# First version of a two-layer relational graph convolution with pre-layernorm, in raw Bass with hand-placed semaphores on all five engines

A Trainium2 kernel in raw Bass, reviewed for correctness before it was run.

## The reference

~~~python
import numpy as np
import jax
import jax.numpy as jnp
def _softmax(x, axis=-1):
    return jax.nn.softmax(x, axis=axis)
def _gelu(x):
    return jax.nn.gelu(x, approximate=True)
def _silu(x):
    return jax.nn.silu(x)
def _sigmoid(x):
    return jax.nn.sigmoid(x)
def _layernorm(x, axis=-1, eps=1e-05):
    m = jnp.mean(x, axis=axis, keepdims=True)
    v = jnp.var(x, axis=axis, keepdims=True)
    return (x - m) / jnp.sqrt(v + eps)
def _scatter_add(tgt, idx, src, axis=0):
    return tgt.at[idx].add(src)
def _segment_sum(src, seg, n):
    return jax.ops.segment_sum(src, seg, n)
kernel_name = 'mk_gnn_preln_d1_gnn_r32_b35723'
def setup_inputs(seed: int=0):
    np.random.seed(seed)
    _w = jnp.asarray
    def _rec_inputs():
        import jax
        import jax.numpy as jnp
        _gk = jax.random.key(seed)
        x = -0.0006008 + 1.001 * jax.random.normal(jax.random.fold_in(_gk, 1), (3125, 128), jnp.float32)
        src = jax.random.randint(jax.random.fold_in(_gk, 2), (50000,), 0, 3125, jnp.int32)
        dst = jax.random.randint(jax.random.fold_in(_gk, 3), (50000,), 0, 3125, jnp.int32)
        _o = jnp.argsort(dst, stable=True)
        src = src[_o]
        dst = dst[_o]
        edge_type_4 = jax.random.randint(jax.random.fold_in(_gk, 12), (50000,), 0, 4, jnp.int32)
        edge_weight = jax.random.uniform(jax.random.fold_in(_gk, 13), (50000,), jnp.float32, 0.0, 0.999996)
        return (x, src, dst, edge_type_4, edge_weight)
    x, src, dst, edge_type_4, edge_weight = _rec_inputs()
    def _L0_gnn_setup():
        import jax, jax.numpy as jnp
        import numpy as np
        NUM_RELATIONS = 4
        N_NODES = 625
        N_EDGES = 10000
        F_IN = 128
        HID = 128
        EMB = 128
        def _rgcn_conv(x, src, dst, edge_type, edge_weight, W, root, bias):
            xj = x[src]
            m = jnp.zeros((xj.shape[0], W.shape[2]), dtype=x.dtype)
            for r in range(W.shape[0]):
                mask = (edge_type == r).astype(x.dtype)[:, None]
                m = m + mask * (xj @ W[r])
            m = m * edge_weight[:, None]
            out = jax.ops.segment_sum(m, dst, num_segments=x.shape[0])
            return out + x @ root + bias
        key = jax.random.key(seed)
        ks = jax.random.split(key, 10)
        return {'x': jax.random.normal(ks[0], (N_NODES, F_IN), dtype=jnp.float32), 'edge_index': jax.random.randint(ks[1], (2, N_EDGES), 0, N_NODES, dtype=jnp.int64 if jax.config.jax_enable_x64 else jnp.int32).astype(jnp.int32), 'edge_type': jax.random.randint(ks[2], (N_EDGES,), 0, NUM_RELATIONS).astype(jnp.int32), 'edge_weight': jax.random.uniform(ks[3], (N_EDGES,), dtype=jnp.float32), 'W1': jax.random.normal(ks[4], (NUM_RELATIONS, F_IN, HID), dtype=jnp.float32) * 0.05, 'root1': jax.random.normal(ks[5], (F_IN, HID), dtype=jnp.float32) * 0.05, 'b1': jax.random.normal(ks[6], (HID,), dtype=jnp.float32) * 0.05, 'W2': jax.random.normal(ks[7], (NUM_RELATIONS, HID, EMB), dtype=jnp.float32) * 0.05, 'root2': jax.random.normal(ks[8], (HID, EMB), dtype=jnp.float32) * 0.05, 'b2': jax.random.normal(ks[9], (EMB,), dtype=jnp.float32) * 0.05}
    _L0_gnn_all = _L0_gnn_setup()
    _L0_gnn_in = {k: v for k, v in _L0_gnn_all.items() if k in ('W1', 'root1', 'b1', 'W2', 'root2', 'b2')}
    del _L0_gnn_all
    return {'x': x, 'src': src, 'dst': dst, 'edge_type_4': edge_type_4, 'edge_weight': edge_weight, 'L0_gnn_W1': _L0_gnn_in['W1'], 'L0_gnn_root1': _L0_gnn_in['root1'], 'L0_gnn_b1': _L0_gnn_in['b1'], 'L0_gnn_W2': _L0_gnn_in['W2'], 'L0_gnn_root2': _L0_gnn_in['root2'], 'L0_gnn_b2': _L0_gnn_in['b2']}
def reference(x, src, dst, edge_type_4, edge_weight, L0_gnn_W1, L0_gnn_root1, L0_gnn_b1, L0_gnn_W2, L0_gnn_root2, L0_gnn_b2):
    import jax
    import jax.numpy as jnp
    def _L0_gnn_ref(x, edge_index, edge_type, edge_weight, W1, root1, b1, W2, root2, b2):
        import jax, jax.numpy as jnp
        import numpy as np
        NUM_RELATIONS = 4
        N_NODES = 625
        N_EDGES = 10000
        F_IN = 128
        HID = 128
        EMB = 128
        def _rgcn_conv(x, src, dst, edge_type, edge_weight, W, root, bias):
            xj = x[src]
            m = jnp.zeros((xj.shape[0], W.shape[2]), dtype=x.dtype)
            for r in range(W.shape[0]):
                mask = (edge_type == r).astype(x.dtype)[:, None]
                m = m + mask * (xj @ W[r])
            m = m * edge_weight[:, None]
            out = jax.ops.segment_sum(m, dst, num_segments=x.shape[0])
            return out + x @ root + bias
        src, dst = (edge_index[0], edge_index[1])
        ew = (edge_weight - edge_weight.min()) / (edge_weight.max() - edge_weight.min() + 1e-08)
        h = jax.nn.relu(_rgcn_conv(x, src, dst, edge_type, ew, W1, root1, b1))
        h = _rgcn_conv(h, src, dst, edge_type, ew, W2, root2, b2)
        return h
    edge_index = jnp.stack([src, dst])
    h = jnp.maximum(_layernorm(x, axis=-1), 0.0)
    x = x + _L0_gnn_ref(h, edge_index, edge_type_4, edge_weight, L0_gnn_W1, L0_gnn_root1, L0_gnn_b1, L0_gnn_W2, L0_gnn_root2, L0_gnn_b2)
    return x
_drawn_inputs = setup_inputs
def setup_inputs(seed=0):
    import zlib
    import numpy as np
    out = dict(_drawn_inputs(seed))
    spreads = {}
    factors = {}
    for name, (base, spread) in spreads.items():
        noise = np.random.default_rng([zlib.crc32(name.encode()), seed]).standard_normal(out[name].shape)
        drawn = base * np.exp(spread * noise) if base else spread * noise
        out[name] = jnp.asarray(drawn.astype(out[name].dtype))
    for name, factor in factors.items():
        out[name] = (out[name] * factor).astype(out[name].dtype)
    return out
~~~

## The kernel

A first version; none has passed the check yet.

The kernel computes relu(layernorm(x)), runs two weighted relational graph convolutions, and adds the residual. Each layer first writes a DRAM table holding every node's product with all four relation matrices. It then gathers one row per edge and reduces groups of 512 destination-sorted edges into a 64-node window, using a weighted selection matrix on TensorE. Edges that fall outside the window take a separate guarded path. Evacuation of the 512-column product is shared between VectorE and ScalarE, and four-slot rings with per-slot semaphores keep the DMAs and engines overlapped.

~~~python
import concourse.bass as bass
from concourse import mybir
from contextlib import ExitStack
P = 128
N_NODES = 3125
N_EDGES = 50000
F = 128
R = 4
BLOCKS = -(-N_NODES // P)
NODES = BLOCKS * P
GROUP = 4
TILES = -(-N_EDGES // (P * GROUP)) * GROUP
GROUPS = TILES // GROUP
WINDOW = 64
SLOTS = 4
def gnn_kernel(nc, x_rows, x_cols, src, dst, group_base, edge_type, edge_weight,
               W1, root1, b1, W2, root2, b2, out_cols):
    fp32 = mybir.dt.float32
    i32 = mybir.dt.int32
    ALU = mybir.AluOpType
    ACT = mybir.ActivationFunctionType
    AX = mybir.AxisListType
    ds = bass.ds
    ctx = ExitStack()
    with ctx:
        def sb(name, shape, dt=fp32):
            return ctx.enter_context(nc.sbuf_tensor(name, shape, dt))
        def ps(name, shape):
            return ctx.enter_context(nc.psum_tensor(name, shape, fp32))
        def sem(name):
            return ctx.enter_context(nc.semaphore(name))
        table = [nc.dram_tensor(f"message_rows{l}", [NODES * R, F], fp32, kind="Internal").ap() for l in range(2)]
        x_sb = sb("x_sb", [P, BLOCKS * F])
        xT_sb = sb("xT_sb", [P, NODES])
        W_sb = [sb(f"W_sb{l}", [P, R * F]) for l in range(2)]
        root_sb = [sb(f"root_sb{l}", [P, F]) for l in range(2)]
        b_sb = [sb(f"b_sb{l}", [P, 1]) for l in range(2)]
        src_sb = sb("src_sb", [P, TILES], i32)
        type_sb = sb("type_sb", [P, TILES], i32)
        dst_sb = sb("dst_sb", [P, TILES], i32)
        base_sb = sb("base_sb", [P, GROUPS], i32)
        ew_sb = sb("ew_sb", [P, TILES])
        row_index = sb("row_index", [P, TILES], i32)
        weight = sb("weight", [P, TILES])
        rel = sb("rel", [P, TILES])
        inside = sb("inside", [P, TILES])
        stray_dst = sb("stray_dst", [P, TILES])
        extremes = sb("extremes", [P, 3])
        extremes_all = sb("extremes_all", [P, 3])
        stray_flag = sb("stray_flag", [P, 1], i32)
        inv_range = sb("inv_range", [P, 2])
        stats = sb("stats", [P, BLOCKS, 6])
        moments = sb("moments", [P, BLOCKS, 2])
        rstd = sb("rstd", [P, BLOCKS])
        shift = sb("shift", [P, BLOCKS])
        eps = sb("eps", [P, 1])
        columns = sb("columns", [P, P])
        identity = sb("identity", [P, P])
        h_rows = sb("h_rows", [P, SLOTS, F])
        h_cols = sb("h_cols", [P, SLOTS, P])
        y_stage = sb("y_stage", [P, SLOTS, R * F])
        sums = [sb(f"sums{l}", [P, NODES]) for l in range(2)]
        select = sb("select", [P, TILES * WINDOW])
        gathered = sb("gathered", [P, SLOTS, GROUP, F])
        stray_select = sb("stray_select", [P, P])
        stray_rel = sb("stray_rel", [P, 1])
        slot_index = sb("slot_index", [P, SLOTS, GROUP], i32)
        stray_index = sb("stray_index", [P, 1], i32)
        y_ps = [ps(f"y_ps{k}", [P, R * F]) for k in range(2)]
        t_ps = [ps(f"t_ps{k}", [P, 512]) for k in range(2)]
        r_ps = [ps(f"r_ps{k}", [P, 512]) for k in range(2)]
        win_ps = [ps(f"win_ps{k}", [P, 512]) for k in range(2)]
        x_loaded = [sem(f"x_loaded{c}") for c in range(5)]
        edges_loaded = sem("edges_loaded")
        params_loaded = sem("params_loaded")
        xT_loaded = sem("xT_loaded")
        constants_ready = sem("constants_ready")
        identity_ready = sem("identity_ready")
        dve_step = sem("dve_step")
        moments_ready = sem("moments_ready")
        rstd_ready = sem("rstd_ready")
        norm_ready = sem("norm_ready")
        extremes_ready = sem("extremes_ready")
        extremes_reduced = sem("extremes_reduced")
        weights_scaled = sem("weights_scaled")
        weights_ready = sem("weights_ready")
        index_ready = sem("index_ready")
        flag_ready = sem("flag_ready")
        h_rows_ready = sem("h_rows_ready")
        transposed = sem("transposed")
        h_cols_ready = [sem(f"h_cols_ready{l}") for l in range(2)]
        y_multiplied = [sem(f"y_multiplied{l}") for l in range(2)]
        y_left_dve = [sem(f"y_left_dve{l}") for l in range(2)]
        y_left_act = [sem(f"y_left_act{l}") for l in range(2)]
        root_added = [sem(f"root_added{l}") for l in range(2)]
        y_stored = [[sem(f"y_stored{l}_{s}") for s in range(SLOTS)] for l in range(2)]
        rows_gathered = [[sem(f"rows_gathered{l}_{s}") for s in range(SLOTS)] for l in range(2)]
        slot_indexed = [sem(f"slot_indexed{l}") for l in range(2)]
        select_ready = sem("select_ready")
        stray_indexed = sem("stray_indexed")
        stray_moved = sem("stray_moved")
        window_summed = [sem(f"window_summed{l}") for l in range(2)]
        window_added = [sem(f"window_added{l}") for l in range(2)]
        stray_gathered = sem("stray_gathered")
        stray_selected = sem("stray_selected")
        stray_summed = sem("stray_summed")
        stray_added = sem("stray_added")
        layer_done = [sem(f"layer_done{l}") for l in range(2)]
        out_stored = sem("out_stored")
        LAPS = BLOCKS // SLOTS - 1
        def over_blocks(eng, step):
            for b in range(SLOTS):
                step(b, b, 0)
            with eng.Fori(1, LAPS) as lap:
                for s in range(SLOTS):
                    step(lap * SLOTS + s, s, lap)
            for b in range(LAPS * SLOTS, BLOCKS):
                step(b, b % SLOTS, b // SLOTS)
        GLAPS = GROUPS // SLOTS
        def over_groups(eng, step):
            for g in range(SLOTS):
                step(g, g, 0)
            with eng.Fori(1, GLAPS) as lap:
                for s in range(SLOTS):
                    step(lap * SLOTS + s, s, lap)
            for g in range(GLAPS * SLOTS, GROUPS):
                step(g, g % SLOTS, g // SLOTS)
        def past(k, n):
            return not isinstance(k, int) or k >= n
        def exists(k, n):
            return not isinstance(k, int) or k < n
        block = ctx.enter_context(nc.Block())
        @block.sync
        def _(sp):
            per = BLOCKS // 5
            for c in range(5):
                sp.dma_start(x_sb[:, c * per * F:(c + 1) * per * F].rearrange("p (b f) -> p b f", f=F),
                             x_rows[c * per * P:(c + 1) * per * P, :].rearrange("(b p) f -> p b f", p=P)
                             ).then_inc(x_loaded[c], 16)
            sp.dma_start(xT_sb[:, :], x_cols).then_inc(xT_loaded, 16)
            for l in range(2):
                y_view = table[l].rearrange("(n r) f -> n (r f)", r=R)
                def store(b, s, lap):
                    sp.wait_ge(y_left_dve[l], b + 1)
                    sp.wait_ge(y_left_act[l], b + 1)
                    sp.dma_start(y_view[ds(b * P, P), :], y_stage[:, s, :]).then_inc(y_stored[l][s], 16)
                over_blocks(sp, store)
            sp.wait_ge(layer_done[1], 1)
            sp.dma_start(out_cols, sums[1][:, :]).then_inc(out_stored, 16)
            sp.wait_ge(out_stored, 16)
        @block.gpsimd
        def _(pool):
            nc.gpsimd.iota(columns[:, :], pattern=[[1, P]], base=0, channel_multiplier=0,
                           allow_small_or_imprecise_dtypes=True).then_inc(constants_ready, 1)
            nc.gpsimd.memset(eps[:, :], 1e-5).then_inc(constants_ready, 1)
            nc.gpsimd.memset(identity[:, :], 0.0).then_inc(identity_ready, 1)
            pool.wait_ge(identity_ready, 1)
            nc.gpsimd.affine_select(out=identity[:, :], in_=identity[:, :], compare_op=ALU.not_equal, fill=1.0,
                                    base=0, pattern=[[-1, P]], channel_multiplier=1).then_inc(identity_ready, 1)
            pool.wait_ge(extremes_ready, 1)
            nc.gpsimd.partition_all_reduce(extremes_all[:, :], extremes[:, :], P,
                                           bass.bass_isa.ReduceOp.max).then_inc(extremes_reduced, 1)
            pool.wait_ge(weights_scaled, 1)
            tail = N_EDGES // P
            nc.gpsimd.affine_select(out=weight[:, tail:], in_=weight[:, tail:], compare_op=ALU.is_ge, fill=0.0,
                                    base=N_EDGES - 1 - tail * P, pattern=[[-P, TILES - tail]],
                                    channel_multiplier=-1).then_inc(weights_ready, 1)
            for l in range(2):
                for s in range(SLOTS):
                    pool.wait_ge(y_stored[l][s], 16 * len(range(s, BLOCKS, SLOTS)))
                def gather(g, s, lap):
                    pool.wait_ge(index_ready, 1)
                    pool.wait_ge(slot_indexed[l], g + 1)
                    for k in range(GROUP):
                        nc.gpsimd.indirect_dma_start(
                            out=gathered[:, s, k, :], out_offset=None, in_=table[l],
                            in_offset=bass.IndirectOffsetOnAxis(ap=slot_index[:, s, k:k + 1], axis=0),
                        ).then_inc(rows_gathered[l][s], 16)
                over_groups(pool, gather)
                pool.wait_ge(window_summed[l], GROUPS)
                pool.wait_ge(flag_ready, 1)
                strays = pool.value_load(stray_flag[0:1, 0:1], min_val=0, max_val=1)
                with pool.If(strays != 0):
                    with pool.Fori(0, TILES) as t:
                        pool.wait_ge(index_ready, 1)
                        pool.wait_ge(stray_indexed, t + l * TILES + 1)
                        nc.gpsimd.indirect_dma_start(
                            out=gathered[:, 0, 0, :], out_offset=None, in_=table[l],
                            in_offset=bass.IndirectOffsetOnAxis(ap=stray_index[:, :], axis=0),
                        ).then_inc(stray_gathered, 16)
        @block.scalar
        def _(act):
            act.dma_start(W_sb[0][:, :], W1).then_inc(params_loaded, 16)
            act.dma_start(root_sb[0][:, :], root1).then_inc(params_loaded, 16)
            act.dma_start(b_sb[0][:, :], b1).then_inc(params_loaded, 16)
            act.dma_start(dst_sb[:, :], dst).then_inc(edges_loaded, 16)
            act.dma_start(base_sb[:, :], group_base.partition_broadcast(P)).then_inc(edges_loaded, 16)
            act.dma_start(ew_sb[:, :], edge_weight).then_inc(edges_loaded, 16)
            act.dma_start(src_sb[:, :], src).then_inc(edges_loaded, 16)
            act.dma_start(type_sb[:, :], edge_type).then_inc(edges_loaded, 16)
            act.dma_start(W_sb[1][:, :], W2).then_inc(params_loaded, 16)
            act.dma_start(root_sb[1][:, :], root2).then_inc(params_loaded, 16)
            act.dma_start(b_sb[1][:, :], b2).then_inc(params_loaded, 16)
            act.wait_ge(constants_ready, 2)
            act.wait_ge(moments_ready, 1)
            nc.scalar.activation(rstd[:, :], moments[:, :, 1], ACT.Sqrt, bias=eps[:, :]).then_inc(rstd_ready, 1)
            act.wait_ge(norm_ready, 1)
            def normalise(b, s):
                if past(b, SLOTS):
                    act.wait_ge(transposed, b - SLOTS + 1)
                nc.scalar.activation(h_rows[:, s, :], x_sb[:, ds(b * F, F)], ACT.Relu,
                                     bias=shift[:, ds(b, 1)], scale=rstd[:, ds(b, 1)]).then_inc(h_rows_ready, 1)
            def relu(b, s):
                if past(b, SLOTS):
                    act.wait_ge(y_multiplied[1], b - SLOTS + 1)
                nc.scalar.activation(h_cols[:, s, :], sums[0][:, ds(b * P, P)], ACT.Relu
                                     ).then_inc(h_cols_ready[1], 1)
            for l in range(2):
                prepare = normalise if l == 0 else relu
                if l == 1:
                    act.wait_ge(layer_done[0], 1)
                prepare(0, 0)
                prepare(1, 1)
                def step(b, s, lap):
                    if exists(b + 2, BLOCKS):
                        prepare(b + 2, (s + 2) % SLOTS)
                    act.wait_ge(y_multiplied[l], b + 1)
                    if past(b, SLOTS):
                        act.wait_ge(y_stored[l][s], 16 * lap)
                    nc.scalar.copy(y_stage[:, s, 256:], y_ps[s % 2][:, 256:]).then_inc(y_left_act[l], 1)
                over_blocks(act, step)
                act.wait_ge(index_ready, 1)
                def place_index(g, s, lap):
                    if past(g, SLOTS):
                        act.wait_ge(window_summed[l], g - SLOTS + 1)
                    nc.scalar.copy(slot_index[:, s, :], row_index[:, ds(g * GROUP, GROUP)]
                                   ).then_inc(slot_indexed[l], 1)
                over_groups(act, place_index)
        @block.vector
        def _(dve):
            steps = [0]
            def link(instruction):
                steps[0] += 1
                instruction.then_inc(dve_step, 1)
                dve.wait_ge(dve_step, steps[0])
            for c in range(5):
                dve.wait_ge(x_loaded[c], 16)
                for b in range(c * 5, c * 5 + 5):
                    last = nc.vector.bn_stats(stats[:, b, :], x_sb[:, b * F:(b + 1) * F])
            link(last)
            for b in range(BLOCKS):
                last = nc.vector.bn_aggr(moments[:, b, :], stats[:, b, :])
            last.then_inc(moments_ready, 1)
            dve.wait_ge(rstd_ready, 1)
            link(nc.vector.reciprocal(rstd[:, :], rstd[:, :]))
            nc.vector.scalar_tensor_tensor(out=shift[:, :], in0=moments[:, :, 0], scalar=-1.0, in1=rstd[:, :],
                                           op0=ALU.mult, op1=ALU.mult).then_inc(norm_ready, 1)
            def take_transposed(b, s):
                dve.wait_ge(transposed, b + 1)
                if past(b, SLOTS):
                    dve.wait_ge(y_multiplied[0], b - SLOTS + 1)
                nc.vector.tensor_copy(h_cols[:, s, :], t_ps[s % 2][:, 0:P]).then_inc(h_cols_ready[0], 1)
            def table_stage(l):
                dve.wait_ge(params_loaded, 96)
                if l == 0:
                    take_transposed(0, 0)
                else:
                    dve.wait_ge(xT_loaded, 16)
                def step(b, s, lap):
                    if l == 0 and exists(b + 1, BLOCKS):
                        take_transposed(b + 1, (s + 1) % SLOTS)
                    dve.wait_ge(y_multiplied[l], b + 1)
                    if past(b, SLOTS):
                        dve.wait_ge(y_stored[l][s], 16 * lap)
                    nc.vector.tensor_copy(y_stage[:, s, 0:256], y_ps[s % 2][:, 0:256]).then_inc(y_left_dve[l], 1)
                    if l == 0:
                        nc.vector.tensor_scalar(sums[0][:, ds(b * P, P)], r_ps[s % 2][:, 0:P], b_sb[0][:, :], None,
                                                ALU.add).then_inc(root_added[0], 1)
                    else:
                        nc.vector.scalar_tensor_tensor(out=sums[1][:, ds(b * P, P)], in0=r_ps[s % 2][:, 0:P],
                                                       scalar=b_sb[1][:, :], in1=xT_sb[:, ds(b * P, P)],
                                                       op0=ALU.add, op1=ALU.add).then_inc(root_added[1], 1)
                over_blocks(dve, step)
            def edge_preparation():
                dve.wait_ge(edges_loaded, 80)
                nc.vector.scalar_tensor_tensor(out=row_index[:, :], in0=src_sb[:, :], scalar=float(R),
                                               in1=type_sb[:, :], op0=ALU.mult, op1=ALU.add).then_inc(index_ready, 1)
                nc.vector.tensor_reduce(out=extremes[:, 0:1], in_=ew_sb[:, :], axis=AX.X, op=ALU.max)
                nc.vector.tensor_reduce(out=extremes[:, 1:2], in_=ew_sb[:, :], axis=AX.X, op=ALU.min, negate=True)
                link(nc.vector.tensor_tensor(rel[:, :].rearrange("p (g k) -> p g k", k=GROUP),
                                             dst_sb[:, :].rearrange("p (g k) -> p g k", k=GROUP),
                                             base_sb[:, :, None].to_broadcast([P, GROUPS, GROUP]), ALU.subtract))
                link(nc.vector.tensor_scalar(inside[:, :], rel[:, :], 0.0, None, ALU.is_ge))
                link(nc.vector.scalar_tensor_tensor(out=inside[:, :], in0=rel[:, :], scalar=float(WINDOW),
                                                    in1=inside[:, :], op0=ALU.is_lt, op1=ALU.mult))
                link(nc.vector.tensor_reduce(out=inv_range[:, 0:1], in_=inside[:, :], axis=AX.X, op=ALU.min))
                nc.vector.tensor_scalar(extremes[:, 2:3], inv_range[:, 0:1], -1.0, 1.0, ALU.mult, ALU.add
                                        ).then_inc(extremes_ready, 1)
                link(nc.vector.scalar_tensor_tensor(out=stray_dst[:, :], in0=inside[:, :], scalar=-65536.0,
                                                    in1=dst_sb[:, :], op0=ALU.mult, op1=ALU.add))
                dve.wait_ge(extremes_reduced, 1)
                nc.vector.tensor_copy(stray_flag[:, :], extremes_all[:, 2:3]).then_inc(flag_ready, 1)
                link(nc.vector.tensor_scalar(inv_range[:, 0:1], extremes_all[:, 0:1], extremes_all[:, 1:2], 1e-8,
                                             ALU.add, ALU.add))
                link(nc.vector.reciprocal(inv_range[:, 1:2], inv_range[:, 0:1]))
                nc.vector.tensor_scalar(weight[:, :], ew_sb[:, :], extremes_all[:, 1:2], inv_range[:, 1:2],
                                        ALU.add, ALU.mult).then_inc(weights_scaled, 1)
                dve.wait_ge(weights_ready, 1)
                dve.wait_ge(constants_ready, 2)
            AHEAD = 4
            def build_select(g):
                for k in range(GROUP):
                    t = g * GROUP + k
                    last = nc.vector.tensor_scalar(select[:, ds(t * WINDOW, WINDOW)], columns[:, 0:WINDOW],
                                                   rel[:, ds(t, 1)], weight[:, ds(t, 1)],
                                                   ALU.is_equal, ALU.mult)
                last.then_inc(select_ready, 1)
            def edge_stage(l):
                if l == 0:
                    for g in range(AHEAD):
                        build_select(g)
                def step(g, s, lap):
                    if l == 0 and exists(g + AHEAD, GROUPS):
                        build_select(g + AHEAD)
                    base = dve.value_load(base_sb[0:1, ds(g, 1)], min_val=0, max_val=N_NODES - 1)
                    dve.wait_ge(window_summed[l], g + 1)
                    if past(g, 1):
                        dve.wait_ge(window_added[l], g)
                    nc.vector.tensor_tensor(sums[l][:, ds(base, WINDOW)], sums[l][:, ds(base, WINDOW)],
                                            win_ps[s % 2][:, 0:WINDOW], ALU.add).then_inc(window_added[l], 1)
                if l == 0:
                    for g in range(SLOTS):
                        step(g, g, 0)
                    with dve.Fori(1, GLAPS - 1) as lap:
                        for s in range(SLOTS):
                            step(lap * SLOTS + s, s, lap)
                    for g in range((GLAPS - 1) * SLOTS, GROUPS):
                        step(g, g % SLOTS, g // SLOTS)
                else:
                    over_groups(dve, step)
                dve.wait_ge(window_added[l], GROUPS)
            def stray_stage(l):
                strays = dve.value_load(stray_flag[0:1, 0:1], min_val=0, max_val=1)
                with dve.If(strays != 0):
                    with dve.Fori(0, TILES) as t:
                        done = (t + l * TILES) * BLOCKS
                        dve.wait_ge(stray_selected, done)
                        nc.vector.tensor_copy(stray_index[:, :], row_index[:, ds(t, 1)]).then_inc(stray_indexed, 1)
                        nc.vector.tensor_copy(stray_rel[:, :], stray_dst[:, ds(t, 1)]).then_inc(stray_moved, 1)
                        with dve.Fori(0, BLOCKS) as b:
                            dve.wait_ge(stray_moved, done + t + l * TILES + b + 1)
                            nc.vector.tensor_scalar(stray_select[:, :], columns[:, :], stray_rel[:, :],
                                                    weight[:, ds(t, 1)], ALU.is_equal, ALU.mult
                                                    ).then_inc(stray_selected, 1)
                            dve.wait_ge(stray_selected, done + b + 1)
                            nc.vector.tensor_scalar(stray_rel[:, :], stray_rel[:, :], -float(P), None,
                                                    ALU.add).then_inc(stray_moved, 1)
                            dve.wait_ge(stray_summed, done + b + 1)
                            nc.vector.tensor_tensor(sums[l][:, ds(b * P, P)], sums[l][:, ds(b * P, P)],
                                                    win_ps[0][:, 0:P], ALU.add).then_inc(stray_added, 1)
                            dve.wait_ge(stray_added, done + b + 1)
            table_stage(0)
            edge_preparation()
            edge_stage(0)
            stray_stage(0)
            dve.sem_inc(layer_done[0], 1)
            table_stage(1)
            edge_stage(1)
            stray_stage(1)
            dve.sem_inc(layer_done[1], 1)
        @block.tensor
        def _(pe):
            pe.wait_ge(identity_ready, 2)
            pe.wait_ge(params_loaded, 96)
            def transpose(b, s):
                pe.wait_ge(h_rows_ready, b + 1)
                if past(b, 2):
                    pe.wait_ge(h_cols_ready[0], b - 1)
                nc.tensor.transpose(t_ps[s % 2][:, 0:P], h_rows[:, s, :], identity[:, :]).then_inc(transposed, 1)
            for l in range(2):
                if l == 0:
                    transpose(0, 0)
                def step(b, s, lap):
                    if l == 0 and exists(b + 1, BLOCKS):
                        transpose(b + 1, (s + 1) % SLOTS)
                    pe.wait_ge(h_cols_ready[l], b + 1)
                    if past(b, 2):
                        pe.wait_ge(y_left_dve[l], b - 1)
                        pe.wait_ge(y_left_act[l], b - 1)
                        pe.wait_ge(root_added[l], b - 1)
                    nc.tensor.matmul(y_ps[s % 2][:, :], h_cols[:, s, :], W_sb[l][:, :], start=True, stop=True)
                    nc.tensor.matmul(r_ps[s % 2][:, 0:P], root_sb[l][:, :], h_cols[:, s, :], start=True, stop=True
                                     ).then_inc(y_multiplied[l], 1)
                over_blocks(pe, step)
                def reduce_group(g, s, lap):
                    if l == 0:
                        pe.wait_ge(select_ready, g + 1)
                    pe.wait_ge(rows_gathered[l][s], 16 * GROUP * (lap + 1))
                    if past(g, 2):
                        pe.wait_ge(window_added[l], g - 1)
                    for k in range(GROUP):
                        last = nc.tensor.matmul(win_ps[s % 2][:, 0:WINDOW], gathered[:, s, k, :],
                                                select[:, ds((g * GROUP + k) * WINDOW, WINDOW)],
                                                start=(k == 0), stop=(k == GROUP - 1))
                    last.then_inc(window_summed[l], 1)
                over_groups(pe, reduce_group)
                pe.wait_ge(flag_ready, 1)
                pe.wait_ge(window_added[l], GROUPS)
                strays = pe.value_load(stray_flag[0:1, 0:1], min_val=0, max_val=1)
                with pe.If(strays != 0):
                    with pe.Fori(0, TILES) as t:
                        done = (t + l * TILES) * BLOCKS
                        with pe.Fori(0, BLOCKS) as b:
                            pe.wait_ge(stray_gathered, (t + l * TILES + 1) * 16)
                            pe.wait_ge(stray_selected, done + b + 1)
                            pe.wait_ge(stray_added, done + b)
                            nc.tensor.matmul(win_ps[0][:, 0:P], gathered[:, 0, 0, :], stray_select[:, :],
                                             start=True, stop=True).then_inc(stray_summed, 1)
def kernel(x, src, dst, edge_type_4, edge_weight, L0_gnn_W1, L0_gnn_root1, L0_gnn_b1,
           L0_gnn_W2, L0_gnn_root2, L0_gnn_b2):
    import numpy as np
    import concourse.bacc as bacc
    from concourse.bass_utils import run_bass_kernel_spmd
    def by_tile(a):
        return np.ascontiguousarray(np.pad(np.asarray(a), (0, TILES * P - N_EDGES), mode="edge").reshape(TILES, P).T)
    def relations_side_by_side(w):
        return np.ascontiguousarray(np.asarray(w).transpose(1, 0, 2).reshape(F, R * F))
    x_padded = np.pad(np.asarray(x), ((0, NODES - N_NODES), (0, 0)))
    dst_tiles = by_tile(dst)
    arrays = {
        "x_rows": x_padded,
        "x_cols": np.ascontiguousarray(x_padded.T),
        "src": by_tile(src),
        "dst": dst_tiles,
        "group_base": np.ascontiguousarray(dst_tiles[0, ::GROUP]),
        "edge_type": by_tile(edge_type_4),
        "edge_weight": by_tile(edge_weight),
        "W1": relations_side_by_side(L0_gnn_W1),
        "root1": np.asarray(L0_gnn_root1),
        "b1": np.asarray(L0_gnn_b1).reshape(F, 1),
        "W2": relations_side_by_side(L0_gnn_W2),
        "root2": np.asarray(L0_gnn_root2),
        "b2": np.asarray(L0_gnn_b2).reshape(F, 1),
    }
    nc = bacc.Bacc("TRN2", target_bir_lowering=False, num_devices=1)
    args = [nc.dram_tensor(name, a.shape, mybir.dt.from_np(a.dtype), kind="ExternalInput").ap()
            for name, a in arrays.items()]
    out = nc.dram_tensor("out_cols", (F, NODES), mybir.dt.float32, kind="ExternalOutput").ap()
    gnn_kernel(nc, *args, out)
    result = run_bass_kernel_spmd(nc, [arrays], core_ids=[0])
    return np.ascontiguousarray(result.results[0]["out_cols"].T[:N_NODES])
~~~

## The check

The check is the build for the chip, then a run in the instruction-level simulator with its race detector on. The run must end, and the outputs must be finite and agree with the reference within bounds. The ways it can end:

A. it passes
B. a data race: two accesses to the same memory (SBUF, PSUM or DRAM) that nothing orders, a PSUM bank conflict among them
C. a semaphore race: a wait that different increments can meet, or an increment or clear that is not ordered with a wait and can change what the wait sees
D. deadlock or hang: instructions wait on each other for ever, whether the build finds the cycle, the simulator stops, or the run times out
E. NaN or inf turns up in an output or on the way
F. wrong values: finite, but they differ from the reference by more than the check allows
G. a read of memory that was never written or still holds another tile's data, or an access out of bounds
H. the build refuses the kernel: no space, an operand or instruction that the hardware rules do not allow, or a check of the builder such as low-precision accumulation
I. the chip stops the program with an error

## The review, before the run

Constants: BLOCKS 25, NODES 3200, TILES 392, GROUPS 98, LAPS 5, GLAPS 24.

**Space.** SBUF comes to about 194,200 bytes per partition, of which `select` takes 100,352. That is under the roughly 208 KiB usable. PSUM is exactly eight one-bank tensors. There are 64 semaphores.

**Loop coverage.** `over_blocks` covers 0–3, 4–19 and 20–24. `over_groups` covers 0–3, 4–95 and 96–97. The layer-0 edge loop stops at g=91, so `build_select(g + AHEAD)` reaches at most 95 inside it, and the tail builds 96 and 97.

**y_ps, the least trusted place.**
- PE writes `y_ps[s % 2]`, a full 2 KiB bank.
- VectorE runs `tensor_copy(y_stage[:, s, 0:256], y_ps[s % 2][:, 0:256])`.
- ScalarE runs `copy(y_stage[:, s, 256:], y_ps[s % 2][:, 256:])`.
- Both wait for `y_multiplied[l] >= b + 1` and the same `y_stored` count. Neither waits for the other's `y_left_*`.
- Each copy covers 256 columns on all 128 partitions, so the two become eligible together in the same bank and all four quadrants. This can occur for each of 25 blocks in both layers.
- The columns are disjoint and both accesses are reads, so no bytes conflict. The Trainium skill's PSUM page nevertheless counts two engines in one bank and quadrant as a collision, reads against reads and disjoint columns included.
- Reuse by PE is guarded by both `y_left_dve` and `y_left_act >= b - 1`. Only the pair of readers is unordered.

**Other PSUM banks.**
- `t_ps`: the transpose waits for `h_cols_ready[0] >= b - 1`. Safe.
- `r_ps`: only VectorE reads it, and PE waits for `root_added >= b - 1`. Safe.
- `win_ps`: PE waits for `window_added >= g - 1`, and between layers for all 98. Safe.

**SBUF rings.**
- `h_rows` reuse waits for `transposed >= b - 3`, and `h_cols` reuse for `y_multiplied >= b - 3`.
- `y_stage` reuse waits for `y_stored >= 16 * lap`. Only one store per slot semaphore is in flight.
- `slot_index` and `gathered`: `place_index` waits for `window_summed >= g - 3`, and the gather waits for `slot_indexed >= g + 1`, so the old group is consumed first. Each group adds 64 to `rows_gathered`, and PE waits for `64 * (lap + 1)`.
- Layer 1 reuses every ring behind `layer_done[0]`, directly or transitively.

**VectorE chain.**
- Read-after-write pairs are separated by `link` or a cross-engine round trip.
- Overlapping window updates wait for `window_added >= g`.
- For layer 1, g=0 touches low-numbered blocks finished before the last table store. Later groups wait for a VectorE instruction issued after every `sums[1]` initialisation.
- `stray_flag` is loaded after later links have completed.

**Shared DMA counts.** `edges_loaded` is 5×16 = 80 and `params_loaded` is 6×16 = 96; every wait takes the whole total. The gather waits for 7, 6, 6 and 6 stores on the four slots, which covers the table.

**Deadlock.** Layer-0 lookahead is one block on PE and VectorE and two on ScalarE. Each wait is met by an earlier step. `extremes_ready`, `extremes_reduced`, `weights_scaled` and `weights_ready` alternate between VectorE and GpSimd without a cycle.

**Indices.**
- Row index src·4+type matches the `(n r) f` table view and stays below 12,500, exact in fp32.
- The last possible window ends at 3124+64 = 3188, inside 3200.
- Tail mask `79 - p - 128j >= 0` keeps exactly 50,000 edges.
- 512 sorted edges span about 32 nodes, so the stray path should be skipped.

**Numerics.** All floating-point data is fp32. Padded rows give variance 0 plus eps, so no NaN. Negated minimum, range and reciprocal match the reference. `root`, bias and `xT_sb` enter in feature-major layout, and the output is transposed back. All `sums`, `select` and table bytes are written before use.

**Residual build risk.** Register-addressed scalar pointers, loads inside loops and `partition_all_reduce` depend on the builder accepting them.

The main uncertainty is whether the detector counts two reads in one bank as a conflict. If it does not, a pass is the likeliest result.

Chances: A 0.31, B 0.48, C 0.03, D 0.03, E 0.01, F 0.03, G 0.03, H 0.07, I 0.01.

Forecast: B.

## The result

The version failed with a data race.

~~~text
PsumBankConflict: PSUM bank conflict (core 0): Activation READ(y_ps0) and the earlier DVE READ(y_ps0) both use PSUM bank 0, partitions 0-31, and nothing orders them: the earlier instruction is DVE instruction #55 and engine Activation is only synchronized with DVE instructions through #53. Two engines may not access one 2048-byte PSUM bank within the same 32-partition quadrant at the same time, reads included and whether or not their bytes overlap (here partitions 0-127 on DVE and 0-127 on Activation): the bank is one single-ported RAM per partition and the hardware does not arbitrate. On trn2 the NEFF runs to completion and NRT reports TRAINIUM_NC_ERROR_TYPE_PSUM_COLLISION (NRT_EXEC_COMPLETED_WITH_ERR, code 1004), a colliding read can return corrupted data and a colliding Activation or DVE write is mostly dropped; measured for every pairing of a PE write, an Activation read or write and a DVE read or write in one block, clean across quadrants and across banks. Order the two with a semaphore wait, or put them on different banks. (neuron-cc's scheduler fences such pairs, in a pass concourse does not run; Tile serializes the accesses to each PSUM bank.)
Prior Instruction I-1055 : DVE TensorCopy wait:S[y_multiplied0]>=1 out=[dt.float32@y_stage_set:[[2048, 128], [1, 256]]] in=[dt.float32@y_ps0_set:[[512, 128], [1, 256]]]  update:S[y_left_dve0]++1
Current Instruction I-634 : ACT TensorCopy wait:S[y_multiplied0]>=1 out=[dt.float32@y_stage_set+256:[[2048, 128], [1, 256]]] in=[dt.float32@y_ps0_set+256:[[512, 128], [1, 256]]]  update:S[y_left_act0]++1
~~~

## The repair

A later version passed the same check. Against the failing version:

~~~diff
--- before.py
+++ after.py
@@ -90,12 +90,12 @@
         transposed = sem("transposed")
         h_cols_ready = [sem(f"h_cols_ready{l}") for l in range(2)]
         y_multiplied = [sem(f"y_multiplied{l}") for l in range(2)]
-        y_left_dve = [sem(f"y_left_dve{l}") for l in range(2)]
-        y_left_act = [sem(f"y_left_act{l}") for l in range(2)]
+        y_staged = [sem(f"y_staged{l}") for l in range(2)]
         root_added = [sem(f"root_added{l}") for l in range(2)]
         y_stored = [[sem(f"y_stored{l}_{s}") for s in range(SLOTS)] for l in range(2)]
         rows_gathered = [[sem(f"rows_gathered{l}_{s}") for s in range(SLOTS)] for l in range(2)]
         slot_indexed = [sem(f"slot_indexed{l}") for l in range(2)]
+        gathers_begun = sem("gathers_begun")
         select_ready = sem("select_ready")
         stray_indexed = sem("stray_indexed")
         stray_moved = sem("stray_moved")
@@ -141,8 +141,7 @@
             for l in range(2):
                 y_view = table[l].rearrange("(n r) f -> n (r f)", r=R)
                 def store(b, s, lap):
-                    sp.wait_ge(y_left_dve[l], b + 1)
-                    sp.wait_ge(y_left_act[l], b + 1)
+                    sp.wait_ge(y_staged[l], b + 1)
                     sp.dma_start(y_view[ds(b * P, P), :], y_stage[:, s, :]).then_inc(y_stored[l][s], 16)
                 over_blocks(sp, store)
             sp.wait_ge(layer_done[1], 1)
@@ -169,8 +168,8 @@
                 for s in range(SLOTS):
                     pool.wait_ge(y_stored[l][s], 16 * len(range(s, BLOCKS, SLOTS)))
                 def gather(g, s, lap):
-                    pool.wait_ge(index_ready, 1)
                     pool.wait_ge(slot_indexed[l], g + 1)
+                    pool.sem_inc(gathers_begun, 1)
                     for k in range(GROUP):
                         nc.gpsimd.indirect_dma_start(
                             out=gathered[:, s, k, :], out_offset=None, in_=table[l],
@@ -182,8 +181,8 @@
                 strays = pool.value_load(stray_flag[0:1, 0:1], min_val=0, max_val=1)
                 with pool.If(strays != 0):
                     with pool.Fori(0, TILES) as t:
-                        pool.wait_ge(index_ready, 1)
                         pool.wait_ge(stray_indexed, t + l * TILES + 1)
+                        pool.sem_inc(gathers_begun, 1)
                         nc.gpsimd.indirect_dma_start(
                             out=gathered[:, 0, 0, :], out_offset=None, in_=table[l],
                             in_offset=bass.IndirectOffsetOnAxis(ap=stray_index[:, :], axis=0),
@@ -210,24 +209,17 @@
                     act.wait_ge(transposed, b - SLOTS + 1)
                 nc.scalar.activation(h_rows[:, s, :], x_sb[:, ds(b * F, F)], ACT.Relu,
                                      bias=shift[:, ds(b, 1)], scale=rstd[:, ds(b, 1)]).then_inc(h_rows_ready, 1)
-            def relu(b, s):
-                if past(b, SLOTS):
-                    act.wait_ge(y_multiplied[1], b - SLOTS + 1)
-                nc.scalar.activation(h_cols[:, s, :], sums[0][:, ds(b * P, P)], ACT.Relu
-                                     ).then_inc(h_cols_ready[1], 1)
             for l in range(2):
-                prepare = normalise if l == 0 else relu
-                if l == 1:
-                    act.wait_ge(layer_done[0], 1)
-                prepare(0, 0)
-                prepare(1, 1)
+                if l == 0:
+                    normalise(0, 0)
+                    normalise(1, 1)
                 def step(b, s, lap):
-                    if exists(b + 2, BLOCKS):
-                        prepare(b + 2, (s + 2) % SLOTS)
+                    if l == 0 and exists(b + 2, BLOCKS):
+                        normalise(b + 2, (s + 2) % SLOTS)
                     act.wait_ge(y_multiplied[l], b + 1)
                     if past(b, SLOTS):
                         act.wait_ge(y_stored[l][s], 16 * lap)
-                    nc.scalar.copy(y_stage[:, s, 256:], y_ps[s % 2][:, 256:]).then_inc(y_left_act[l], 1)
+                    nc.scalar.copy(y_stage[:, s, :], y_ps[s % 2][:, :]).then_inc(y_staged[l], 1)
                 over_blocks(act, step)
                 act.wait_ge(index_ready, 1)
                 def place_index(g, s, lap):
@@ -260,19 +252,21 @@
                 if past(b, SLOTS):
                     dve.wait_ge(y_multiplied[0], b - SLOTS + 1)
                 nc.vector.tensor_copy(h_cols[:, s, :], t_ps[s % 2][:, 0:P]).then_inc(h_cols_ready[0], 1)
+            def relu(b, s):
+                if past(b, SLOTS):
+                    dve.wait_ge(y_multiplied[1], b - SLOTS + 1)
+                nc.vector.tensor_scalar(h_cols[:, s, :], sums[0][:, ds(b * P, P)], 0.0, None, ALU.max
+                                        ).then_inc(h_cols_ready[1], 1)
             def table_stage(l):
                 dve.wait_ge(params_loaded, 96)
-                if l == 0:
-                    take_transposed(0, 0)
-                else:
+                columns_of_h = take_transposed if l == 0 else relu
+                columns_of_h(0, 0)
+                if l == 1:
                     dve.wait_ge(xT_loaded, 16)
                 def step(b, s, lap):
-                    if l == 0 and exists(b + 1, BLOCKS):
-                        take_transposed(b + 1, (s + 1) % SLOTS)
+                    if exists(b + 1, BLOCKS):
+                        columns_of_h(b + 1, (s + 1) % SLOTS)
                     dve.wait_ge(y_multiplied[l], b + 1)
-                    if past(b, SLOTS):
-                        dve.wait_ge(y_stored[l][s], 16 * lap)
-                    nc.vector.tensor_copy(y_stage[:, s, 0:256], y_ps[s % 2][:, 0:256]).then_inc(y_left_dve[l], 1)
                     if l == 0:
                         nc.vector.tensor_scalar(sums[0][:, ds(b * P, P)], r_ps[s % 2][:, 0:P], b_sb[0][:, :], None,
                                                 ALU.add).then_inc(root_added[0], 1)
@@ -385,8 +379,7 @@
                         transpose(b + 1, (s + 1) % SLOTS)
                     pe.wait_ge(h_cols_ready[l], b + 1)
                     if past(b, 2):
-                        pe.wait_ge(y_left_dve[l], b - 1)
-                        pe.wait_ge(y_left_act[l], b - 1)
+                        pe.wait_ge(y_staged[l], b - 1)
                         pe.wait_ge(root_added[l], b - 1)
                     nc.tensor.matmul(y_ps[s % 2][:, :], h_cols[:, s, :], W_sb[l][:, :], start=True, stop=True)
                     nc.tensor.matmul(r_ps[s % 2][:, 0:P], root_sb[l][:, :], h_cols[:, s, :], start=True, stop=True
~~~

## Which parts matter

Each of these was run through the same check:

- the repair without its part at lines 172 to 174 (from `pool.wait_ge(index_ready, 1)`) of the failing version: passed the check
- the repair without its part at lines 185 to 226 (from `pool.wait_ge(index_ready, 1)`) of the failing version: failed with a data race ("RaceCondition: Single-core race (core 0) / WRITE(h_cols) without proper synchronization with prior op WRITE(h_cols) which is Activation instruction #161, but this WRITE is only synchronized with Activation instructions through #160. / Prior Instruction I-795 : ACT Activation wait:S[layer_done0]>=1 out=[dt.float32@h_cols_set:[[512, 128], [1, 128]]] in=[dt.float32@sums0_set:[[3200, 128], [1, 128]], 0, 1, 0] func=ActivationFunctionType.Relu  update:S[h_cols_ready1]++1")

## Why

**The fault.** In every block of each layer's table stage, two engines evacuate one PSUM bank. VectorE runs `nc.vector.tensor_copy(y_stage[:, s, 0:256], y_ps[s % 2][:, 0:256])`. ScalarE runs `nc.scalar.copy(y_stage[:, s, 256:], y_ps[s % 2][:, 256:])`. `y_ps` is `[P, R * F]`, which is 512 fp32 columns or exactly one 2 KiB bank, so both halves lie in the same bank on all 128 partitions.

**Missing order.** Both copies are released by the same increment, through `wait_ge(y_multiplied[l], b + 1)`. The only other wait placed directly before either copy, on `y_stored[l][s]`, is also common to both. Neither engine waits for the other's `y_left_dve` or `y_left_act`. SP and PE wait on those, but that orders the later store and the next matmul, not the two readers.

**How the message arises.** Both printed instructions carry `wait:S[y_multiplied0]>=1`, which is block 0 of layer 0.

- VectorE's datapath instructions up to there, counted from one, are 25 `bn_stats`, 25 `bn_aggr`, the reciprocal (51), the `shift` product (52), `take_transposed` for block 0 (53), `take_transposed` for block 1 (54) and the `y_stage` copy (55).
- That count matches "DVE instruction #55".
- ScalarE's wait on `y_multiplied` reaches back through PE's matmul to `h_cols_ready[0] >= 1`, which is instruction 53. This matches "only synchronized with DVE instructions through #53".

The copy at 55 is therefore unordered with ScalarE's copy. Both are reads of disjoint columns, but the check treats the bank as single-ported per partition.

**What removes it.** The repair gives `y_ps` one reader. ScalarE now runs `nc.scalar.copy(y_stage[:, s, :], y_ps[s % 2][:, :]).then_inc(y_staged[l], 1)`, and VectorE's copy with its `y_stored` wait is deleted. SP and PE wait on `y_staged[l]` in place of the two old semaphores. PE's write and ScalarE's read of each bank stay ordered both ways, so this cures the collision and does not merely quiet the checker. No run leaves these lines out alone; the claim rests on the message and the code.

**What has nothing to do with it.**

- Replacing the `index_ready` wait in `gather` by `pool.sem_inc(gathers_begun, 1)` is shown irrelevant: the repair without lines 172 to 174 passed. The dropped wait was redundant there, because ScalarE waits for `index_ready` before it raises `slot_indexed`.
- The same swap in the stray loop was not run alone. Nothing printed waits on `gathers_begun`.
- The ReLU of layer 1 moves from ScalarE to VectorE. The run without lines 185 to 226 failed, but that variant keeps ScalarE's `relu` while VectorE's new one stays. Two engines then write `h_cols` and raise `h_cols_ready[1]`, both after layer 0 is done and unordered with each other. It shows that the move must be made on both sides, not that `y_ps` needed it.

**Not settled.** Keeping `relu` on ScalarE throughout, with only the `y_ps` change, was not run. Nor was the alternative of keeping the split and adding `act.wait_ge(y_left_dve[l], b + 1)` before ScalarE's copy, which would also order the readers. The failing run prints one report, so it does not show what else might have followed it.

## On a chip

Yes, if the two copies overlap in time, which being released by one increment makes likely. The Trainium skill's PSUM page reports ScalarE and VectorE reads of one bank and quadrant, disjoint columns included, raising `PSUM_COLLISION` on 20 of 20 executes in tests whose two streams overlapped: the run completes with status 1004 and colliding readers mostly get wrong data. Here that would corrupt rows of the message table; no chip run of this kernel is shown.

## The review in hindsight

The forecast was right, and for the right reason. The deciding step was to compare the release conditions of the two copies: "Neither waits for the other's `y_left_*`." It then did not stop at disjoint columns and reads only, but sized `y_ps` as one whole bank and applied the bank-and-quadrant rule.

The one flaw is the hedge. It called "whether the detector counts two reads in one bank as a conflict" the main uncertainty and left 0.31 on a pass. The page it cited states the rule for reads against reads at disjoint columns, and the forecast options put a PSUM bank conflict among the data races. The places it marked safe around `t_ps`, `r_ps` and `win_ps` drew no report in the version that passed, which keeps those waits.

## What to carry to other kernels

When the evacuation of one PSUM tile is split between VectorE and ScalarE, compare what releases each half: if both wait on the same matmul semaphore and neither waits on the other, they can collide in any bank and 32-partition quadrant they share, even as reads of disjoint columns. Split by bank or by 32-partition quadrant, order the two with a wait, or give the bank one reader, and check that the next matmul into the bank still waits for every reader. When work moves from one engine to another, remove it from the old engine in the same change, or both will write the buffer and raise its semaphore.
